# Setup phase reordered: input DMA order and queues, and the interleaving of the R-power chain, the L transposes and splits, and the FR products across all engines

A Trainium2 kernel in raw Bass, reviewed for correctness before it was run.

## The reference

~~~python
import numpy as np
import jax
import jax.numpy as jnp
def _softmax(x, axis=-1):
    return jax.nn.softmax(x, axis=axis)
def _gelu(x):
    return jax.nn.gelu(x, approximate=True)
def _silu(x):
    return jax.nn.silu(x)
def _sigmoid(x):
    return jax.nn.sigmoid(x)
def _layernorm(x, axis=-1, eps=1e-05):
    m = jnp.mean(x, axis=axis, keepdims=True)
    v = jnp.var(x, axis=axis, keepdims=True)
    return (x - m) / jnp.sqrt(v + eps)
def _scatter_add(tgt, idx, src, axis=0):
    return tgt.at[idx].add(src)
def _segment_sum(src, seg, n):
    return jax.ops.segment_sum(src, seg, n)
kernel_name = 'mk_adj_preln_d1_adj_r2_e445af'
def setup_inputs(seed: int=0):
    np.random.seed(seed)
    _w = jnp.asarray
    def _rec_inputs():
        import jax
        import jax.numpy as jnp
        _gk = jax.random.key(seed)
        x = 7.22e-05 + 1 * jax.random.normal(jax.random.fold_in(_gk, 1), (16, 512, 128), jnp.float32)
        _w = (1.0 + jnp.arange(512, dtype=jnp.float32)) ** (-0.5)
        _w = _w / _w.mean()
        _pij = jnp.clip(0.015625 * _w[:, None] * _w[None, :], 0.0, 1.0)
        _a = jax.random.uniform(jax.random.fold_in(_gk, 2), (512, 512)) < _pij
        _a = jnp.logical_or(_a, jnp.swapaxes(_a, -1, -2))
        _a = jnp.logical_or(_a, jnp.eye(512, dtype=bool))
        _af = _a.astype(jnp.float32)
        _af = _af * jax.random.uniform(jax.random.fold_in(_gk, 3), (512, 512), jnp.float32, 0.05, 0.000976562)
        adj = _af
        return (x, adj)
    x, adj = _rec_inputs()
    def _L0_gnn_setup():
        import jax, jax.numpy as jnp
        import numpy as np
        N_STEPS = 8
        SPATIAL_SCALE = 1.0
        key = jax.random.key(seed)
        ks = jax.random.split(key, 6)
        B, N, D = (32, 512, 128)
        x = jax.random.normal(ks[0], (B, N, D), dtype=jnp.float32)
        adj_mx = jax.random.uniform(ks[1], (N, N), dtype=jnp.float32) / N
        alpha_train = jnp.ones((N,), dtype=jnp.float32)
        w = jnp.eye(D, dtype=jnp.float32) + 0.01 * jax.random.normal(ks[2], (D, D), dtype=jnp.float32)
        d = jax.random.uniform(ks[3], (D,), dtype=jnp.float32)
        fc_in_w = jax.random.normal(ks[4], (D, D), dtype=jnp.float32) * (1.0 / np.sqrt(D))
        fc_in_b = jnp.zeros((D,), dtype=jnp.float32)
        return {'x': x, 'adj_mx': adj_mx, 'alpha_train': alpha_train, 'w': w, 'd': d, 'fc_in_w': fc_in_w, 'fc_in_b': fc_in_b, 'vt': 0}
    _L0_gnn_all = _L0_gnn_setup()
    _L0_gnn_in = {k: v for k, v in _L0_gnn_all.items() if k in ('alpha_train', 'w', 'd', 'fc_in_w', 'fc_in_b')}
    del _L0_gnn_all
    return {'x': x, 'adj': adj, 'L0_gnn_alpha_train': _L0_gnn_in['alpha_train'], 'L0_gnn_w': _L0_gnn_in['w'], 'L0_gnn_d': _L0_gnn_in['d'], 'L0_gnn_fc_in_w': _L0_gnn_in['fc_in_w'], 'L0_gnn_fc_in_b': _L0_gnn_in['fc_in_b']}
def reference(x, adj, L0_gnn_alpha_train, L0_gnn_w, L0_gnn_d, L0_gnn_fc_in_w, L0_gnn_fc_in_b):
    import jax
    import jax.numpy as jnp
    def _L0_gnn_ref(x, adj_mx, alpha_train, w, d, fc_in_w, fc_in_b, vt):
        import jax, jax.numpy as jnp
        import numpy as np
        N_STEPS = 8
        SPATIAL_SCALE = 1.0
        x0 = jax.lax.stop_gradient(x)
        h = jnp.einsum('bnd,ed->bne', x, fc_in_w) + fc_in_b
        alph = jax.nn.sigmoid(alpha_train)[:, None]
        d_clamped = jnp.clip(d, 0.0, 1.0)
        w_eff = w * d_clamped @ w.T
        dt = jnp.float32(SPATIAL_SCALE / N_STEPS)
        def euler_step(h, _):
            ax = jnp.einsum('nm,bmd->bnd', adj_mx, h)
            f = alph * 0.5 * (ax - h) + h @ w_eff - h + x0
            return (h + dt * f, None)
        h, _ = jax.lax.scan(euler_step, h, None, length=N_STEPS)
        return h
    h = jnp.maximum(_layernorm(x, axis=-1), 0.0)
    x = x + _L0_gnn_ref(h, adj, L0_gnn_alpha_train, L0_gnn_w, L0_gnn_d, L0_gnn_fc_in_w, L0_gnn_fc_in_b, 0)
    return x
_drawn_inputs = setup_inputs
def setup_inputs(seed=0):
    import zlib
    import numpy as np
    out = dict(_drawn_inputs(seed))
    spreads = {'L0_gnn_alpha_train': (1.0, 0.2), 'L0_gnn_fc_in_b': (0.0, 0.1)}
    factors = {}
    for name, (base, spread) in spreads.items():
        noise = np.random.default_rng([zlib.crc32(name.encode()), seed]).standard_normal(out[name].shape)
        drawn = base * np.exp(spread * noise) if base else spread * noise
        out[name] = jnp.asarray(drawn.astype(out[name].dtype))
    for name, factor in factors.items():
        out[name] = (out[name] * factor).astype(out[name].dtype)
    return out
~~~

## The kernel before

This version passed the check below.

~~~python
from contextlib import ExitStack
from math import comb
import concourse.bass as bass
from concourse import mybir
ALU = mybir.AluOpType
ACT = mybir.ActivationFunctionType
AX = mybir.AxisListType
F32 = mybir.dt.float32
F32R = mybir.dt.float32r
P = 128
STEPS = 8
DT = 1.0 / STEPS
EPS = 1e-5
GB = 4
def build(nc, x, adj, alpha, w, d, fc_w, fc_b, out):
    B, N, D = x.shape
    T = N // P
    G = B // GB
    assert D == P and N == T * P and GB * D == 512 and N == 512 and B == G * GB
    place = {3 * (2 - c) + s: (s, c) for s in range(3) for c in range(3)}
    x_dram = x.rearrange("b (p t) d -> b p (t d)", t=T)
    out_dram = out.rearrange("(g b) (p t) d -> g t p b d", b=GB, t=T)
    adj_dram = adj.rearrange("(p t) m -> t p m", t=T)
    with ExitStack() as ctx:
        def sb(name, shape, dt=F32):
            return ctx.enter_context(nc.sbuf_tensor(name, shape, dt))
        def psum(name, shape):
            return ctx.enter_context(nc.psum_tensor(name, shape, F32))
        def sem(name):
            return ctx.enter_context(nc.semaphore(name))
        def pair(name, shape):
            return sb(name + "_hi", shape, F32R), sb(name + "_lo", shape, F32R)
        xs = sb("xs", [P, B, T, D])
        ident = sb("ident", [P, P])
        ones, unused = sb("ones", [P, 1]), sb("unused", [P, 2])
        binom = sb("binom", [P, STEPS + 1])
        adj_sb = sb("adj_sb", [P, T, N])
        alpha_sb = sb("alpha_sb", [P, T])
        exp_alpha = sb("exp_alpha", [P, T])
        gate = sb("gate", [P, T])
        diag = sb("diag", [P, T])
        L = sb("L", [P, T, T, P])
        L_hi, L_lo = pair("L", [P, T, T, P])
        LT_hi, LT_lo = pair("LT", [P, T, N])
        L2T_hi, L2T_lo = pair("L2T", [P, T, N])
        L3T_hi, L3T_lo = pair("L3T", [P, T, N])
        w_sb = sb("w_sb", [P, P])
        d_sb = sb("d_sb", [P, 1])
        d_clip = sb("d_clip", [P, 1])
        wT = sb("wT", [P, P])
        wTd = sb("wTd", [P, P])
        fc_sb = sb("fc_sb", [P, P])
        b_rows = sb("b_rows", [P, P])
        R = sb("R", [P, STEPS + 1, P])
        C = sb("C", [P, 3, 3 * P])
        C_hi, C_lo = pair("C", [P, 3, 3 * P])
        u_col = sb("u_col", [P, T, 3])
        u_split = sb("u_split", [P, T, P], F32R)
        u_rows = sb("u_rows", [P, N])
        g_raw = sb("g_raw", [P, STEPS + 1])
        g_col = sb("g_col", [P, P])
        g_rows = sb("g_rows", [P, P])
        bias = sb("bias", [P, T * D])
        stats = sb("stats", [P, T, 6])
        halves, halves_apart, apart_sq = sb("halves", [P, T, 2]), sb("halves_apart", [P, T]), sb("apart_sq", [P, T])
        mean = sb("mean", [P, T])
        var_eps, std, rstd0, newton, rstd = (sb(n, [P, T]) for n in ("var_eps", "std", "rstd0", "newton", "rstd"))
        normed = [sb(f"normed{n}", [P, T, D]) for n in range(2)]
        x0 = [pair(f"x0_{n}", [P, T, D]) for n in range(2)]
        srcT = [[pair(f"src{s}T_{n}", [P, N]) for s in range(3)] for n in range(2)]
        q2_hi, q2_lo = pair("q2", [P, T, GB, D])
        g_terms = adj_sb[:].rearrange("p t n -> p (t n)")[:, 0:(STEPS + 1) * P].rearrange("p (k n) -> p k n", n=P)
        r1 = adj_sb[:].rearrange("p t (b d) -> p t b d", b=GB)
        y1_sum = [sb(f"y1_sum{n}", [P, GB * D]) for n in range(2)]
        y1_hi, y1_lo = (a[:].rearrange("p t c q -> p t (c q)") for a in (L_hi, L_lo))
        psW = psum("psW", [P, T, 512])
        psZ = psum("psZ", [P, 2, 512])
        psT = psum("psT", [P, 512])
        psS = psum("psS", [P, 512])
        adj_in = [sem(f"adj_in{t}") for t in range(T)]
        alpha_in, w_in, d_in, fc_in, b_in = (sem(n) for n in ("alpha_in", "w_in", "d_in", "fc_in", "b_in"))
        x_in = [sem(f"x_in{j}") for j in range(GB)]
        zeros_set, ident_set, r0_set, binom_set = (sem(n) for n in ("zeros_set", "ident_set", "r0_set", "binom_set"))
        ones_set, u_zero = sem("ones_set"), sem("u_zero")
        exp_set, gate_chain, gate_set = sem("exp_set"), sem("gate_chain"), sem("gate_set")
        L_scaled, L_set, L_hi_set, L_lo_set = sem("L_scaled"), sem("L_set"), sem("L_hi_set"), sem("L_lo_set")
        LT_done, LT_hi_set, LT_lo_set = sem("LT_done"), sem("LT_hi_set"), sem("LT_lo_set")
        L2T_done, L2T_hi_set, L2T_lo_set = sem("L2T_done"), sem("L2T_hi_set"), sem("L2T_lo_set")
        L3T_done, L3T_hi_set, L3T_lo_set = sem("L3T_done"), sem("L3T_hi_set"), sem("L3T_lo_set")
        d_set, wT_done, wTd_set = sem("d_set"), sem("wT_done"), sem("wTd_set")
        R_done, R_set = sem("R_done"), sem("R_set")
        FR_done, FR_set, C_sum, C_hi_set, C_lo_set = sem("FR_done"), sem("FR_set"), sem("C_sum"), sem("C_hi_set"), sem("C_lo_set")
        g_terms_set, g_raw_set, g_set, g_rows_done, g_rows_set = sem("g_terms_set"), sem("g_raw_set"), sem("g_set"), sem("g_rows_done"), sem("g_rows_set")
        u_chain, u_split_set, u_rows_done, u_rows_set = sem("u_chain"), sem("u_split_set"), sem("u_rows_done"), sem("u_rows_set")
        u_cols_done, bias_done, bias_set = sem("u_cols_done"), sem("bias_done"), sem("bias_set")
        ln_chain, std_set, normed_set, x0_hi_set, x0_lo_set = sem("ln_chain"), sem("std_set"), sem("normed_set"), sem("x0_hi_set"), sem("x0_lo_set")
        xT_done, xT_hi_set, xT_lo_set = sem("xT_done"), sem("xT_hi_set"), sem("xT_lo_set")
        z_done, z_hi_set, z_lo_set = sem("z_done"), sem("z_hi_set"), sem("z_lo_set")
        c_done, q2_lo_set, c_hi_set, c_lo_set, bias_added = sem("c_done"), sem("q2_lo_set"), sem("c_hi_set"), sem("c_lo_set"), sem("bias_added")
        y1_done, y1_sum_set, y1_hi_set, y1_lo_set = sem("y1_done"), sem("y1_sum_set"), sem("y1_hi_set"), sem("y1_lo_set")
        y_done, y_set, stored = sem("y_done"), sem("y_set"), sem("stored")
        WARM_UP = 8
        LN = 9
        LN_VAR = 5
        block = ctx.enter_context(nc.Block())
        @block.sync
        def _(sp):
            sp.dma_start(alpha_sb[:], alpha.rearrange("(p t) -> p t", t=T)).then_inc(alpha_in, 16)
            sp.dma_start(adj_sb[:, 0, :], adj_dram[0]).then_inc(adj_in[0], 16)
            sp.dma_start(w_sb[:], w).then_inc(w_in, 16)
            sp.dma_start(adj_sb[:, 1, :], adj_dram[1]).then_inc(adj_in[1], 16)
            sp.dma_start(d_sb[:], d.rearrange("(p o) -> p o", o=1)).then_inc(d_in, 16)
            for t in range(2, T):
                sp.dma_start(adj_sb[:, t, :], adj_dram[t]).then_inc(adj_in[t], 16)
            for j in range(GB):
                sp.dma_start(xs[:, j, :, :], x_dram[j]).then_inc(x_in[j], 16)
            with sp.Fori(1, G) as g:
                for j in range(GB):
                    sp.wait_ge(x_in[j], 16 * g)
                    sp.dma_start(xs[:, bass.ds(GB * g + j, 1), :, :],
                                 x_dram[bass.ds(GB * g + j, 1)].rearrange("o p n -> (o p) n")).then_inc(x_in[j], 16)
            with sp.Fori(0, G) as g:
                for t in range(T):
                    sp.wait_ge(y_set, T * g + t + 1)
                    sp.dma_start(out_dram[bass.ds(g, 1), t].rearrange("o p b d -> (o p) b d"),
                                 xs[:, bass.ds(GB * g, GB), t, :]).then_inc(stored, 16)
            sp.wait_ge(stored, 16 * G * T)
        @block.gpsimd
        def _(pool):
            nc.gpsimd.memset(ident[:], 0.0).then_inc(zeros_set, 1)
            pool.wait_ge(zeros_set, 1)
            nc.gpsimd.affine_select(out=ident[:], in_=ident[:], compare_op=ALU.not_equal, fill=1.0, base=0,
                                    pattern=[[-1, P]], channel_multiplier=1).then_inc(ident_set, 1)
            pool.wait_ge(ident_set, 1)
            nc.gpsimd.tensor_copy(R[:, STEPS, :], ident[:]).then_inc(r0_set, 1)
            for k in range(STEPS + 1):
                ins = nc.gpsimd.memset(binom[:, k:k + 1], float(comb(STEPS, k)))
            ins.then_inc(binom_set, 1)
            for t in range(T):
                pool.wait_ge(L_hi_set, t + 1)
                nc.gpsimd.tensor_tensor(L_lo[:, t], L[:, t], L_hi[:, t].bitcast(F32), ALU.subtract).then_inc(L_lo_set, 1)
            pool.wait_ge(R_set, 4)
            pool.wait_ge(b_in, 16)
            pool.wait_ge(L_set, T)
            nc.gpsimd.tensor_tensor(g_terms, R[:], b_rows[:].rearrange("p (o n) -> p o n", o=1)
                                    .to_broadcast([P, STEPS + 1, P]), ALU.mult).then_inc(g_terms_set, 1)
            def group(g):
                for j in range(GB):
                    pool.wait_ge(c_lo_set, 2 * (GB * g + j) + 2)
                    xb = xs[:, bass.ds(GB * g + j, 1), :, :].rearrange("p o t d -> p (o t d)")
                    nc.gpsimd.tensor_tensor(xb, xb, bias[:], ALU.add).then_inc(bias_added, 1)
            pool.wait_ge(bias_set, 1)
            with pool.Fori(0, G) as g:
                group(g)
        @block.scalar
        def _(act):
            act.wait_ge(ones_set, 1)
            nc.scalar.activation(unused[:, 0:1], ones[:], ACT.Exp)
            act.dma_start(fc_sb[:], fc_w).then_inc(fc_in, 16)
            act.dma_start(b_rows[:], fc_b.partition_broadcast(P)).then_inc(b_in, 16)
            act.wait_ge(alpha_in, 16)
            nc.scalar.activation(exp_alpha[:], alpha_sb[:], ACT.Exp, scale=-1.0).then_inc(exp_set, 1)
            nc.scalar.activation(unused[:, 1:2], ones[:], ACT.Sqrt)
            def power_of_r(n, lo, hi):
                act.wait_ge(R_done, n)
                nc.scalar.activation(R[:, lo:hi, :], psS[:, 0:(hi - lo) * P], ACT.Copy).then_inc(R_set, 1)
            def split_L(t):
                act.wait_ge(L_set, t + 1)
                nc.scalar.activation(L_hi[:, t], L[:, t], ACT.Copy).then_inc(L_hi_set, 1)
            def power_hi(done, count, hi, hi_set, t):
                act.wait_ge(done, count)
                nc.scalar.activation(hi[:, t, :], psW[:, t, :], ACT.Copy).then_inc(hi_set, 1)
            def fr_scaled(n):
                act.wait_ge(FR_done, n + 1)
                for k in range(3 * n, 3 * n + 3):
                    s, c = place[k]
                    ins = nc.scalar.activation(C[:, s, c * P:(c + 1) * P], psS[:, (k - 3 * n) * P:(k - 3 * n + 1) * P],
                                               ACT.Copy, scale=float(comb(STEPS, k)))
                ins.then_inc(FR_set, 1)
            def deviation(i):
                act.wait_ge(ln_chain, LN * i + LN_VAR)
                nc.scalar.activation(std[:], var_eps[:], ACT.Sqrt).then_inc(std_set, 1)
            def x0_hi(i, n):
                act.wait_ge(normed_set, i + 1)
                if not (isinstance(i, int) and i < 2):
                    act.wait_ge(z_done, 2 * i - 2)
                nc.scalar.activation(x0[n][0][:], normed[n][:], ACT.Relu).then_inc(x0_hi_set, 1)
            def xT_hi(i, n):
                act.wait_ge(xT_done, i + 1)
                nc.scalar.activation(srcT[n][0][0][:], psT[:], ACT.Relu).then_inc(xT_hi_set, 1)
            def z_hi(i, n, s):
                act.wait_ge(z_done, 2 * i + s)
                nc.scalar.activation(srcT[n][s][0][:], psZ[:, s - 1, :], ACT.Copy).then_inc(z_hi_set, 1)
            def c_hi(i, j):
                for h in range(2):
                    act.wait_ge(c_done, 2 * i + h + 1)
                    nc.scalar.activation(q2_hi[:, 2 * h:2 * h + 2, j, :], psW[:, 2 * h:2 * h + 2, 0:P], ACT.Copy)
                    nc.scalar.activation(r1[:, 2 * h:2 * h + 2, j, :], psW[:, 2 * h:2 * h + 2, P:2 * P],
                                         ACT.Copy).then_inc(c_hi_set, 1)
            def y1_hi_part(g):
                for t in range(T):
                    act.wait_ge(y1_sum_set, T * g + t + 1)
                    nc.scalar.activation(y1_hi[:, t], y1_sum[t % 2][:], ACT.Copy).then_inc(y1_hi_set, 1)
            def group(g, last=False):
                xT_hi(GB * g + 2, 0)
                z_hi(GB * g + 2, 0, 1)
                z_hi(GB * g + 2, 0, 2)
                c_hi(GB * g + 1, 1)
                xT_hi(GB * g + 3, 1)
                z_hi(GB * g + 3, 1, 1)
                z_hi(GB * g + 3, 1, 2)
                if not last:
                    deviation(GB * g + 4)
                c_hi(GB * g + 2, 2)
                if not last:
                    x0_hi(GB * g + 4, 0)
                    deviation(GB * g + 5)
                c_hi(GB * g + 3, 3)
                if not last:
                    x0_hi(GB * g + 5, 1)
                    deviation(GB * g + 6)
                    xT_hi(GB * g + 4, 0)
                    z_hi(GB * g + 4, 0, 1)
                    z_hi(GB * g + 4, 0, 2)
                    x0_hi(GB * g + 6, 0)
                    deviation(GB * g + 7)
                y1_hi_part(g)
                if not last:
                    xT_hi(GB * g + 5, 1)
                    z_hi(GB * g + 5, 1, 1)
                    z_hi(GB * g + 5, 1, 2)
                    x0_hi(GB * g + 7, 1)
                    c_hi(GB * g + 4, 0)
            split_L(0)
            power_of_r(1, 7, 8)
            split_L(1)
            split_L(2)
            power_of_r(2, 6, 7)
            split_L(3)
            for t in range(T):
                power_hi(LT_done, 1, LT_hi, LT_hi_set, t)
            power_of_r(3, 4, 6)
            deviation(0)
            x0_hi(0, 0)
            power_hi(L2T_done, 1, L2T_hi, L2T_hi_set, 0)
            power_of_r(4, 0, 4)
            power_hi(L2T_done, 2, L2T_hi, L2T_hi_set, 1)
            fr_scaled(0)
            deviation(1)
            power_hi(L2T_done, 3, L2T_hi, L2T_hi_set, 2)
            fr_scaled(1)
            power_hi(L2T_done, 4, L2T_hi, L2T_hi_set, 3)
            x0_hi(1, 1)
            fr_scaled(2)
            xT_hi(0, 0)
            z_hi(0, 0, 1)
            for t in range(T):
                power_hi(L3T_done, t + 1, L3T_hi, L3T_hi_set, t)
            act.wait_ge(C_sum, STEPS)
            nc.scalar.activation(C_hi[:], C[:], ACT.Copy).then_inc(C_hi_set, 1)
            deviation(2)
            z_hi(0, 0, 2)
            xT_hi(1, 1)
            z_hi(1, 1, 1)
            x0_hi(2, 0)
            z_hi(1, 1, 2)
            deviation(3)
            x0_hi(3, 1)
            c_hi(0, 0)
            with act.Fori(0, G - 1) as g:
                group(g)
            group(G - 1, last=True)
        @block.tensor
        def _(pe):
            def product(o, a, b, start, stop):
                nc.tensor.matmul(o, a[0], b[0], start=start, stop=False)
                nc.tensor.matmul(o, a[0], b[1], start=False, stop=False)
                return nc.tensor.matmul(o, a[1], b[0], start=False, stop=stop)
            def power_tile(b_hi, b_lo, t):
                for k in range(T):
                    ins = product(psW[:, t, :], (L_hi[:, k, t, :], L_lo[:, k, t, :]), (b_hi[:, k, :], b_lo[:, k, :]),
                                  k == 0, k == T - 1)
                return ins
            def transpose_x(i, n):
                pe.wait_ge(normed_set, i + 1)
                if not (isinstance(i, int) and i < 1):
                    pe.wait_ge(xT_lo_set, i)
                for t in range(T):
                    ins = nc.tensor.transpose(psT[:, t * P:(t + 1) * P], normed[n][:, t, :], ident[:])
                ins.then_inc(xT_done, 1)
            def make_z(i, n, s):
                if s == 1:
                    pe.wait_ge(x0_lo_set, i + 1)
                if not (isinstance(i, int) and i < 1):
                    pe.wait_ge(z_lo_set, 2 * i - 2 + s)
                lsT_hi, lsT_lo = (LT_hi, LT_lo) if s == 1 else (L2T_hi, L2T_lo)
                for m in range(T):
                    ins = product(psZ[:, s - 1, :], (x0[n][0][:, m, :], x0[n][1][:, m, :]),
                                  (lsT_hi[:, m, :], lsT_lo[:, m, :]), m == 0, m == T - 1)
                ins.then_inc(z_done, 1)
            def make_c(i, j, n):
                pe.wait_ge(xT_lo_set, i + 1)
                pe.wait_ge(z_lo_set, 2 * i + 2)
                for t in range(T):
                    if t % 2 == 0 and j > 0:
                        pe.wait_ge(c_lo_set, 2 * i - 1 + t // 2)
                    if t % 2 == 0 and j == 0 and not (isinstance(i, int) and i == 0):
                        pe.wait_ge(y_set, i - 2 + t)
                    nodes = slice(t * P, (t + 1) * P)
                    for s in range(3):
                        ins = product(psW[:, t, 0:3 * P], (srcT[n][s][0][:, nodes], srcT[n][s][1][:, nodes]),
                                      (C_hi[:, s, :], C_lo[:, s, :]), s == 0, s == 2)
                    if t % 2 == 1:
                        ins.then_inc(c_done, 1)
            def make_y1(g):
                for t in range(T):
                    if t % 2 == 0:
                        pe.wait_ge(c_lo_set, 2 * GB * g + 2 * GB - 1 + t // 2)
                    nodes = slice(t * P, (t + 1) * P)
                    for m in range(T):
                        if t == 0 and m % 2 == 0:
                            pe.wait_ge(q2_lo_set, 2 * GB * g + 2 * GB - 1 + m // 2)
                        ins = product(psW[:, t, :], (L3T_hi[:, m, nodes], L3T_lo[:, m, nodes]),
                                      (q2_hi[:, m], q2_lo[:, m]), m == 0, m == T - 1)
                    ins.then_inc(y1_done, 1)
            def make_y(g):
                for t in range(T):
                    nodes = slice(t * P, (t + 1) * P)
                    for m in range(T):
                        if t == 0:
                            pe.wait_ge(y1_lo_set, T * g + m + 1)
                        ins = product(psW[:, t, :], (L3T_hi[:, m, nodes], L3T_lo[:, m, nodes]),
                                      (y1_hi[:, m], y1_lo[:, m]), m == 0, m == T - 1)
                    ins.then_inc(y_done, 1)
            def group(g, last=False):
                transpose_x(GB * g + 2, 0)
                make_z(GB * g + 2, 0, 1)
                make_z(GB * g + 2, 0, 2)
                make_c(GB * g + 1, 1, 1)
                transpose_x(GB * g + 3, 1)
                make_z(GB * g + 3, 1, 1)
                make_z(GB * g + 3, 1, 2)
                make_c(GB * g + 2, 2, 0)
                make_c(GB * g + 3, 3, 1)
                if not last:
                    transpose_x(GB * g + 4, 0)
                    make_z(GB * g + 4, 0, 1)
                    make_z(GB * g + 4, 0, 2)
                make_y1(g)
                if not last:
                    transpose_x(GB * g + 5, 1)
                    make_z(GB * g + 5, 1, 1)
                    make_z(GB * g + 5, 1, 2)
                make_y(g)
                if not last:
                    make_c(GB * g + 4, 0, 0)
            def u_times(b_hi, b_lo):
                for n, (b, m) in enumerate([(b, m) for b in (b_hi, b_lo) for m in range(T)]):
                    ins = nc.tensor.matmul(psS[:], u_split[:, m, :], b[:, m, :], start=(n == 0), stop=(n == 2 * T - 1))
                ins.then_inc(u_rows_done, 1)
            def u_columns():
                for t in range(T):
                    ins = nc.tensor.transpose(psS[:, t * P:(t + 1) * P], u_rows[:, t * P:(t + 1) * P], ident[:])
                ins.then_inc(u_cols_done, 1)
            def power_of_r(n, by, lo, hi):
                pe.wait_ge(R_set, n)
                nc.tensor.matmul(psS[:, 0:(hi + 1 - lo) * P], R[:, STEPS - by, :],
                                 R[:, STEPS - hi:STEPS + 1 - lo, :], start=True, stop=True).then_inc(R_done, 1)
            def transpose_l(t):
                pe.wait_ge(L_set, t + 1)
                for m in range(T):
                    ins = nc.tensor.transpose(psW[:, m, t * P:(t + 1) * P], L[:, t, m, :], ident[:])
                if t == T - 1:
                    ins.then_inc(LT_done, 1)
            pe.wait_ge(ident_set, 1)
            for _ in range(WARM_UP):
                nc.tensor.matmul(psZ[:, 0, 0:P], ident[:], ident[:], start=True, stop=True)
            pe.wait_ge(w_in, 16)
            nc.tensor.transpose(psS[:, 0:P], w_sb[:], ident[:]).then_inc(wT_done, 1)
            transpose_l(0)
            pe.wait_ge(wTd_set, 1)
            nc.tensor.matmul(psS[:, 0:P], wTd[:], wT[:], start=True, stop=True).then_inc(R_done, 1)
            transpose_l(1)
            transpose_l(2)
            power_of_r(1, 1, 1, 1)
            transpose_l(3)
            power_of_r(2, 2, 1, 2)
            for k in range(T):
                pe.wait_ge(L_lo_set, k + 1)
                pe.wait_ge(LT_lo_set, k + 1)
                ins = product(psW[:, 0, :], (L_hi[:, k, 0, :], L_lo[:, k, 0, :]), (LT_hi[:, k, :], LT_lo[:, k, :]),
                              k == 0, k == T - 1)
            ins.then_inc(L2T_done, 1)
            power_of_r(3, 4, 1, 4)
            power_tile(LT_hi, LT_lo, 1).then_inc(L2T_done, 1)
            pe.wait_ge(fc_in, 16)
            pe.wait_ge(R_set, 4)
            pe.wait_ge(r0_set, 1)
            for n in range(3):
                if n:
                    power_tile(LT_hi, LT_lo, n + 1).then_inc(L2T_done, 1)
                    pe.wait_ge(FR_set, n)
                nc.tensor.matmul(psS[:, 0:3 * P], fc_sb[:], R[:, 3 * n:3 * n + 3, :], start=True,
                                 stop=True).then_inc(FR_done, 1)
            transpose_x(0, 0)
            make_z(0, 0, 1)
            pe.wait_ge(L2T_lo_set, T)
            power_tile(L2T_hi, L2T_lo, 0).then_inc(L3T_done, 1)
            pe.wait_ge(FR_set, 3)
            pe.wait_ge(u_split_set, 1)
            u_times(LT_hi, LT_lo)
            power_tile(L2T_hi, L2T_lo, 1).then_inc(L3T_done, 1)
            pe.wait_ge(u_rows_set, 1)
            pe.wait_ge(g_set, 1)
            nc.tensor.transpose(psS[:, 0:P], g_col[:], ident[:]).then_inc(g_rows_done, 1)
            power_tile(L2T_hi, L2T_lo, 2).then_inc(L3T_done, 1)
            pe.wait_ge(g_rows_set, 1)
            u_columns()
            power_tile(L2T_hi, L2T_lo, 3).then_inc(L3T_done, 1)
            pe.wait_ge(u_split_set, 2)
            for t in range(T):
                ins = nc.tensor.transpose(psS[:, t * P:(t + 1) * P], u_split[:, t, :].bitcast(F32), ident[:])
            ins.then_inc(u_rows_done, 1)
            make_z(0, 0, 2)
            pe.wait_ge(u_rows_set, 2)
            pe.wait_ge(L3T_lo_set, T)
            u_times(L3T_hi, L3T_lo)
            transpose_x(1, 1)
            make_z(1, 1, 1)
            pe.wait_ge(u_rows_set, 3)
            u_columns()
            make_z(1, 1, 2)
            pe.wait_ge(u_split_set, 3)
            u_times(L3T_hi, L3T_lo)
            pe.wait_ge(C_lo_set, 1)
            make_c(0, 0, 0)
            pe.wait_ge(u_rows_set, 4)
            for t in range(T):
                ins = nc.tensor.matmul(psS[:, t * P:(t + 1) * P], u_rows[:, t * P:(t + 1) * P], g_rows[:],
                                       start=True, stop=True)
            ins.then_inc(bias_done, 1)
            with pe.Fori(0, G - 1) as g:
                group(g)
            group(G - 1, last=True)
        @block.vector
        def _(dve):
            def lo_part(lo, full, hi):
                return nc.vector.tensor_tensor(lo, full, hi.bitcast(F32), ALU.subtract)
            def power_lo(hi_set, hi, lo, lo_set, t):
                dve.wait_ge(hi_set, t + 1)
                lo_part(lo[:, t, :], psW[:, t, :], hi[:, t, :]).then_inc(lo_set, 1)
            def statistics(i, j, g):
                dve.wait_ge(x_in[j], 16 * g + 16)
                xb = xs[:, bass.ds(i, 1), :, :]
                for t in range(T):
                    ins = nc.vector.bn_stats(stats[:, t, :], xb[:, :, t, :].rearrange("p o d -> p (o d)"))
                ins.then_inc(ln_chain, 1)
                dve.wait_ge(ln_chain, LN * i + 1)
                nc.vector.tensor_tensor(halves[:], stats[:, :, 1:3], stats[:, :, 4:6], ALU.add)
                nc.vector.tensor_tensor(halves_apart[:], stats[:, :, 1], stats[:, :, 4],
                                        ALU.subtract).then_inc(ln_chain, 1)
                dve.wait_ge(ln_chain, LN * i + 2)
                nc.vector.tensor_scalar(mean[:], halves[:, :, 0], 0.5, None, ALU.mult)
                nc.vector.tensor_tensor(apart_sq[:], halves_apart[:], halves_apart[:], ALU.mult).then_inc(ln_chain, 1)
                dve.wait_ge(ln_chain, LN * i + 3)
                nc.vector.scalar_tensor_tensor(apart_sq[:], apart_sq[:], D / 4.0, halves[:, :, 1], ALU.mult,
                                               ALU.add).then_inc(ln_chain, 1)
                dve.wait_ge(ln_chain, LN * i + 4)
                nc.vector.tensor_scalar(var_eps[:], apart_sq[:], 1.0 / D, EPS, ALU.mult, ALU.add).then_inc(ln_chain, 1)
            def normalize(i, n):
                dve.wait_ge(std_set, i + 1)
                nc.vector.reciprocal(rstd0[:], std[:]).then_inc(ln_chain, 1)
                dve.wait_ge(ln_chain, LN * i + 6)
                nc.vector.tensor_tensor(newton[:], var_eps[:], rstd0[:], ALU.mult).then_inc(ln_chain, 1)
                dve.wait_ge(ln_chain, LN * i + 7)
                nc.vector.scalar_tensor_tensor(newton[:], newton[:], -0.5, rstd0[:], ALU.mult, ALU.mult).then_inc(ln_chain, 1)
                dve.wait_ge(ln_chain, LN * i + 8)
                nc.vector.scalar_tensor_tensor(rstd[:], newton[:], 1.5, rstd0[:], ALU.add, ALU.mult).then_inc(ln_chain, 1)
                dve.wait_ge(ln_chain, LN * i + 9)
                xb = xs[:, bass.ds(i, 1), :, :]
                if not (isinstance(i, int) and i < 2):
                    dve.wait_ge(xT_done, i - 1)
                    dve.wait_ge(x0_hi_set, i - 1)
                for t in range(T):
                    ins = nc.vector.tensor_scalar(normed[n][:, t, :], xb[:, :, t, :].rearrange("p o d -> p (o d)"),
                                                  mean[:, t:t + 1], rstd[:, t:t + 1], ALU.subtract, ALU.mult)
                ins.then_inc(normed_set, 1)
            def relu_lo(lo, full, hi):
                return nc.vector.scalar_tensor_tensor(lo, full, 0.0, hi.bitcast(F32), ALU.max, ALU.subtract)
            def x0_lo(i, n):
                dve.wait_ge(x0_hi_set, i + 1)
                relu_lo(x0[n][1][:], normed[n][:], x0[n][0][:]).then_inc(x0_lo_set, 1)
            def xT_lo(i, n):
                dve.wait_ge(xT_hi_set, i + 1)
                relu_lo(srcT[n][0][1][:], psT[:], srcT[n][0][0][:]).then_inc(xT_lo_set, 1)
            def z_lo(i, n, s):
                dve.wait_ge(z_hi_set, 2 * i + s)
                lo_part(srcT[n][s][1][:], psZ[:, s - 1, :], srcT[n][s][0][:]).then_inc(z_lo_set, 1)
            def c_lo(i, j):
                for h in range(2):
                    dve.wait_ge(c_hi_set, 2 * i + h + 1)
                    t2 = slice(2 * h, 2 * h + 2)
                    lo_part(q2_lo[:, t2, j, :], psW[:, t2, 0:P], q2_hi[:, t2, j, :]).then_inc(q2_lo_set, 1)
                    xb = xs[:, bass.ds(i, 1), t2, :].rearrange("p o t d -> p (o t) d")
                    nc.vector.tensor_tensor(xb, psW[:, t2, 2 * P:3 * P], xb, ALU.add).then_inc(c_lo_set, 1)
            def y1_lo_tile(g, t):
                dve.wait_ge(y1_hi_set, T * g + t + 1)
                lo_part(y1_lo[:, t], y1_sum[t % 2][:], y1_hi[:, t]).then_inc(y1_lo_set, 1)
            def y1_part(g):
                for t in range(T):
                    dve.wait_ge(y1_done, T * g + t + 1)
                    if t >= 2:
                        dve.wait_ge(y1_lo_set, T * g + t - 1)
                    nc.vector.tensor_tensor(y1_sum[t % 2][:], psW[:, t, :], r1[:, t].rearrange("p b d -> p (b d)"),
                                            ALU.add).then_inc(y1_sum_set, 1)
                    if t:
                        y1_lo_tile(g, t - 1)
                y1_lo_tile(g, T - 1)
            def y_part(g):
                dve.wait_ge(bias_added, GB * g + GB)
                for t in range(T):
                    dve.wait_ge(y_done, T * g + t + 1)
                    xg = xs[:, bass.ds(GB * g, GB), t, :]
                    nc.vector.tensor_tensor(xg, psW[:, t, :].rearrange("p (b d) -> p b d", b=GB), xg,
                                            ALU.add).then_inc(y_set, 1)
            def group(g, last=False):
                xT_lo(GB * g + 2, 0)
                z_lo(GB * g + 2, 0, 1)
                z_lo(GB * g + 2, 0, 2)
                c_lo(GB * g + 1, 1)
                xT_lo(GB * g + 3, 1)
                z_lo(GB * g + 3, 1, 1)
                z_lo(GB * g + 3, 1, 2)
                if not last:
                    statistics(GB * g + 4, 0, g + 1)
                c_lo(GB * g + 2, 2)
                if not last:
                    normalize(GB * g + 4, 0)
                    statistics(GB * g + 5, 1, g + 1)
                    x0_lo(GB * g + 4, 0)
                c_lo(GB * g + 3, 3)
                if not last:
                    normalize(GB * g + 5, 1)
                    statistics(GB * g + 6, 2, g + 1)
                    x0_lo(GB * g + 5, 1)
                    xT_lo(GB * g + 4, 0)
                    z_lo(GB * g + 4, 0, 1)
                    z_lo(GB * g + 4, 0, 2)
                    normalize(GB * g + 6, 0)
                    statistics(GB * g + 7, 3, g + 1)
                    x0_lo(GB * g + 6, 0)
                y1_part(g)
                if not last:
                    xT_lo(GB * g + 5, 1)
                    z_lo(GB * g + 5, 1, 1)
                    z_lo(GB * g + 5, 1, 2)
                    normalize(GB * g + 7, 1)
                    x0_lo(GB * g + 7, 1)
                y_part(g)
                if not last:
                    c_lo(GB * g + 4, 0)
            def split_u(n, block_u):
                dve.wait_ge(u_chain, n)
                o = 32 * block_u
                nc.vector.tensor_copy(u_split[:, :, o:o + 3], u_col[:]).then_inc(u_chain, 1)
                dve.wait_ge(u_chain, n + 1)
                lo_part(u_split[:, :, o + 3:o + 6], u_col[:], u_split[:, :, o:o + 3]).then_inc(u_split_set, 1)
            def add_u_columns(n, lo, hi, first):
                dve.wait_ge(u_chain, n)
                columns = psS[:].rearrange("p (t c) -> p t c", c=P)[:, :, 32 + first:32 + first + 3 + hi - lo]
                nc.vector.tensor_copy(u_col[:, :, lo:hi], columns[:, :, 0:hi - lo]).then_inc(u_chain, 1)
                dve.wait_ge(u_chain, n + 1)
                nc.vector.tensor_tensor(u_col[:, :, lo:hi], columns[:, :, 3:3 + hi - lo], u_col[:, :, lo:hi],
                                        ALU.add).then_inc(u_chain, 1)
            def keep_u_rows(done, block_to, block_from):
                dve.wait_ge(u_rows_done, done)
                to, fr = 32 * block_to, 32 * block_from
                nc.vector.tensor_copy(u_rows[to:to + 6, :], psS[fr:fr + 6, :]).then_inc(u_rows_set, 1)
            def make_l(t):
                dve.wait_ge(adj_in[t], 16)
                nc.vector.tensor_scalar(L[:, t], adj_sb[:, t, :].rearrange("p (q c) -> p c q", c=T), gate[:, t:t + 1],
                                        None, ALU.mult).then_inc(L_scaled, 1)
                dve.wait_ge(L_scaled, t + 1)
                nc.vector.scalar_tensor_tensor(L[:, t, t, :], ident[:], diag[:, t:t + 1], L[:, t, t, :], ALU.mult,
                                               ALU.add).then_inc(L_set, 1)
            def polynomial(i):
                if i:
                    dve.wait_ge(C_sum, i)
                for k in range(STEPS - i):
                    s, c = place[k]
                    block_k = C[:, s, c * P:(c + 1) * P]
                    ins = nc.vector.scalar_tensor_tensor(block_k, R[:, STEPS - i, :], DT * comb(k + i, k), block_k,
                                                         ALU.mult, ALU.add)
                ins.then_inc(C_sum, 1)
            nc.vector.memset(ones[:], 1.0).then_inc(ones_set, 1)
            nc.vector.memset(u_split[:].bitcast(F32), 0.0).then_inc(u_zero, 1)
            nc.vector.memset(u_rows[:], 0.0).then_inc(u_zero, 1)
            nc.vector.memset(g_col[:], 0.0).then_inc(u_zero, 1)
            nc.vector.memset(u_col[:], 1.0).then_inc(u_chain, 1)
            dve.wait_ge(exp_set, 1)
            nc.vector.tensor_scalar(exp_alpha[:], exp_alpha[:], 1.0, None, ALU.add).then_inc(gate_chain, 1)
            dve.wait_ge(gate_chain, 1)
            nc.vector.reciprocal(gate[:], exp_alpha[:]).then_inc(gate_chain, 1)
            dve.wait_ge(gate_chain, 2)
            nc.vector.tensor_scalar(gate[:], gate[:], DT * 0.5, None, ALU.mult).then_inc(gate_chain, 1)
            dve.wait_ge(gate_chain, 3)
            nc.vector.tensor_scalar(diag[:], gate[:], -1.0, 1.0 - DT, ALU.mult, ALU.add).then_inc(gate_set, 1)
            dve.wait_ge(gate_set, 1)
            dve.wait_ge(ident_set, 1)
            make_l(0)
            dve.wait_ge(d_in, 16)
            nc.vector.tensor_scalar(d_clip[:], d_sb[:], 0.0, 1.0, ALU.max, ALU.min).then_inc(d_set, 1)
            dve.wait_ge(wT_done, 1)
            nc.vector.tensor_copy(wT[:], psS[:, 0:P])
            dve.wait_ge(d_set, 1)
            nc.vector.tensor_scalar(wTd[:], psS[:, 0:P], d_clip[:, 0:1], DT, ALU.mult, ALU.mult).then_inc(wTd_set, 1)
            for t in range(1, T):
                make_l(t)
            statistics(0, 0, 0)
            for t in range(T):
                power_lo(LT_hi_set, LT_hi, LT_lo, LT_lo_set, t)
            normalize(0, 0)
            statistics(1, 1, 0)
            x0_lo(0, 0)
            dve.wait_ge(u_chain, 1)
            nc.vector.tensor_reduce(u_col[:, :, 1], L[:].rearrange("p t c q -> p t (c q)"), AX.X,
                                    ALU.add).then_inc(u_chain, 1)
            dve.wait_ge(u_zero, 3)
            split_u(2, 1)
            power_lo(L2T_hi_set, L2T_hi, L2T_lo, L2T_lo_set, 0)
            power_lo(L2T_hi_set, L2T_hi, L2T_lo, L2T_lo_set, 1)
            normalize(1, 1)
            statistics(2, 2, 0)
            power_lo(L2T_hi_set, L2T_hi, L2T_lo, L2T_lo_set, 2)
            power_lo(L2T_hi_set, L2T_hi, L2T_lo, L2T_lo_set, 3)
            x0_lo(1, 1)
            dve.wait_ge(FR_set, 3)
            dve.wait_ge(r0_set, 1)
            polynomial(0)
            polynomial(1)
            dve.wait_ge(g_terms_set, 1)
            nc.vector.tensor_reduce(g_raw[:], g_terms, AX.X, ALU.add).then_inc(g_raw_set, 1)
            dve.wait_ge(g_raw_set, 1)
            dve.wait_ge(binom_set, 1)
            blocks = g_col[:, 0:3 * 32].rearrange("p (n c) -> p n c", c=32)
            for o in (0, 3):
                ins = nc.vector.tensor_tensor(blocks[:, :, o:o + 3], g_raw[:].rearrange("p (n c) -> p n c", c=3),
                                              binom[:].rearrange("p (n c) -> p n c", c=3), ALU.mult)
            ins.then_inc(g_set, 1)
            xT_lo(0, 0)
            z_lo(0, 0, 1)
            polynomial(2)
            power_lo(L3T_hi_set, L3T_hi, L3T_lo, L3T_lo_set, 0)
            keep_u_rows(1, 1, 1)
            polynomial(3)
            power_lo(L3T_hi_set, L3T_hi, L3T_lo, L3T_lo_set, 1)
            dve.wait_ge(g_rows_done, 1)
            nc.vector.tensor_copy(g_rows[:], psS[:, 0:P]).then_inc(g_rows_set, 1)
            polynomial(4)
            power_lo(L3T_hi_set, L3T_hi, L3T_lo, L3T_lo_set, 2)
            dve.wait_ge(u_cols_done, 1)
            add_u_columns(3, 2, 3, 1)
            split_u(5, 1)
            for i in range(5, STEPS):
                polynomial(i)
            power_lo(L3T_hi_set, L3T_hi, L3T_lo, L3T_lo_set, 3)
            keep_u_rows(2, 0, 1)
            dve.wait_ge(C_hi_set, 1)
            lo_part(C_lo[:], C[:], C_hi[:]).then_inc(C_lo_set, 1)
            z_lo(0, 0, 2)
            keep_u_rows(3, 1, 1)
            xT_lo(1, 1)
            z_lo(1, 1, 1)
            dve.wait_ge(u_cols_done, 2)
            add_u_columns(6, 0, 3, 0)
            split_u(8, 2)
            normalize(2, 0)
            statistics(3, 3, 0)
            z_lo(1, 1, 2)
            x0_lo(2, 0)
            keep_u_rows(4, 2, 2)
            normalize(3, 1)
            x0_lo(3, 1)
            c_lo(0, 0)
            dve.wait_ge(bias_done, 1)
            nc.vector.tensor_copy(bias[:], psS[:]).then_inc(bias_set, 1)
            with dve.Fori(0, G - 1) as g:
                group(g)
            group(G - 1, last=True)
_INS = ["x", "adj", "L0_gnn_alpha_train", "L0_gnn_w", "L0_gnn_d", "L0_gnn_fc_in_w", "L0_gnn_fc_in_b"]
def kernel(**inputs):
    import numpy as np
    import concourse.bacc as bacc
    from concourse.bass_utils import run_bass_kernel_spmd
    nc = bacc.Bacc("TRN2", target_bir_lowering=False, num_devices=1)
    arrays, args = {}, []
    for name in _INS:
        a = np.ascontiguousarray(inputs[name])
        arrays[f"in_{name}"] = a
        args.append(nc.dram_tensor(f"in_{name}", a.shape, mybir.dt.from_np(a.dtype), kind="ExternalInput").ap())
    args.append(nc.dram_tensor("out_0", arrays["in_x"].shape, F32, kind="ExternalOutput").ap())
    build(nc, *args)
    r = run_bass_kernel_spmd(nc, [arrays], core_ids=[0])
    return r.results[0]["out_0"]
~~~

## The change

The change shortens the serial prologue before the group loop. It loads `w` and `d` first, with `d` on the scalar queue, so that the small chain w → wT → R, R², … R⁸ runs while the adjacency is still arriving. The L transposes and L splits are then slotted between and after the links of that chain, the three fc·R products come after it, before and between the first L2T tiles, and fewer warm-up matmuls are issued. The arithmetic and the steady-state loop are unchanged.

~~~diff
--- before.py
+++ after.py
@@ -98,20 +98,17 @@
         z_done, z_hi_set, z_lo_set = sem("z_done"), sem("z_hi_set"), sem("z_lo_set")
         c_done, q2_lo_set, c_hi_set, c_lo_set, bias_added = sem("c_done"), sem("q2_lo_set"), sem("c_hi_set"), sem("c_lo_set"), sem("bias_added")
         y1_done, y1_sum_set, y1_hi_set, y1_lo_set = sem("y1_done"), sem("y1_sum_set"), sem("y1_hi_set"), sem("y1_lo_set")
         y_done, y_set, stored = sem("y_done"), sem("y_set"), sem("stored")
-        WARM_UP = 8
+        WARM_UP = 5
         LN = 9
         LN_VAR = 5
         block = ctx.enter_context(nc.Block())
         @block.sync
         def _(sp):
+            sp.dma_start(w_sb[:], w).then_inc(w_in, 16)
             sp.dma_start(alpha_sb[:], alpha.rearrange("(p t) -> p t", t=T)).then_inc(alpha_in, 16)
-            sp.dma_start(adj_sb[:, 0, :], adj_dram[0]).then_inc(adj_in[0], 16)
-            sp.dma_start(w_sb[:], w).then_inc(w_in, 16)
-            sp.dma_start(adj_sb[:, 1, :], adj_dram[1]).then_inc(adj_in[1], 16)
-            sp.dma_start(d_sb[:], d.rearrange("(p o) -> p o", o=1)).then_inc(d_in, 16)
-            for t in range(2, T):
+            for t in range(T):
                 sp.dma_start(adj_sb[:, t, :], adj_dram[t]).then_inc(adj_in[t], 16)
             for j in range(GB):
                 sp.dma_start(xs[:, j, :, :], x_dram[j]).then_inc(x_in[j], 16)
             with sp.Fori(1, G) as g:
@@ -141,8 +138,9 @@
                 nc.gpsimd.tensor_tensor(L_lo[:, t], L[:, t], L_hi[:, t].bitcast(F32), ALU.subtract).then_inc(L_lo_set, 1)
             pool.wait_ge(R_set, 4)
             pool.wait_ge(b_in, 16)
             pool.wait_ge(L_set, T)
+            pool.wait_ge(r0_set, 1)
             nc.gpsimd.tensor_tensor(g_terms, R[:], b_rows[:].rearrange("p (o n) -> p o n", o=1)
                                     .to_broadcast([P, STEPS + 1, P]), ALU.mult).then_inc(g_terms_set, 1)
             def group(g):
                 for j in range(GB):
@@ -153,8 +151,9 @@
             with pool.Fori(0, G) as g:
                 group(g)
         @block.scalar
         def _(act):
+            act.dma_start(d_sb[:], d.rearrange("(p o) -> p o", o=1)).then_inc(d_in, 16)
             act.wait_ge(ones_set, 1)
             nc.scalar.activation(unused[:, 0:1], ones[:], ACT.Exp)
             act.dma_start(fc_sb[:], fc_w).then_inc(fc_in, 16)
             act.dma_start(b_rows[:], fc_b.partition_broadcast(P)).then_inc(b_in, 16)
@@ -230,29 +229,31 @@
                     z_hi(GB * g + 5, 1, 1)
                     z_hi(GB * g + 5, 1, 2)
                     x0_hi(GB * g + 7, 1)
                     c_hi(GB * g + 4, 0)
+            power_of_r(1, 7, 8)
+            power_of_r(2, 6, 7)
             split_L(0)
-            power_of_r(1, 7, 8)
+            power_of_r(3, 4, 6)
             split_L(1)
             split_L(2)
-            power_of_r(2, 6, 7)
+            power_of_r(4, 0, 4)
+            power_hi(LT_done, 1, LT_hi, LT_hi_set, 0)
+            power_hi(LT_done, 1, LT_hi, LT_hi_set, 1)
             split_L(3)
-            for t in range(T):
-                power_hi(LT_done, 1, LT_hi, LT_hi_set, t)
-            power_of_r(3, 4, 6)
+            power_hi(LT_done, 1, LT_hi, LT_hi_set, 2)
+            power_hi(LT_done, 1, LT_hi, LT_hi_set, 3)
+            fr_scaled(0)
             deviation(0)
+            power_hi(L2T_done, 1, L2T_hi, L2T_hi_set, 0)
+            fr_scaled(1)
             x0_hi(0, 0)
-            power_hi(L2T_done, 1, L2T_hi, L2T_hi_set, 0)
-            power_of_r(4, 0, 4)
             power_hi(L2T_done, 2, L2T_hi, L2T_hi_set, 1)
-            fr_scaled(0)
+            fr_scaled(2)
             deviation(1)
             power_hi(L2T_done, 3, L2T_hi, L2T_hi_set, 2)
-            fr_scaled(1)
             power_hi(L2T_done, 4, L2T_hi, L2T_hi_set, 3)
             x0_hi(1, 1)
-            fr_scaled(2)
             xT_hi(0, 0)
             z_hi(0, 0, 1)
             for t in range(T):
                 power_hi(L3T_done, t + 1, L3T_hi, L3T_hi_set, t)
@@ -376,33 +377,37 @@
             for _ in range(WARM_UP):
                 nc.tensor.matmul(psZ[:, 0, 0:P], ident[:], ident[:], start=True, stop=True)
             pe.wait_ge(w_in, 16)
             nc.tensor.transpose(psS[:, 0:P], w_sb[:], ident[:]).then_inc(wT_done, 1)
-            transpose_l(0)
             pe.wait_ge(wTd_set, 1)
             nc.tensor.matmul(psS[:, 0:P], wTd[:], wT[:], start=True, stop=True).then_inc(R_done, 1)
+            power_of_r(1, 1, 1, 1)
+            transpose_l(0)
+            power_of_r(2, 2, 1, 2)
             transpose_l(1)
             transpose_l(2)
-            power_of_r(1, 1, 1, 1)
+            power_of_r(3, 4, 1, 4)
             transpose_l(3)
-            power_of_r(2, 2, 1, 2)
+            def fr_product(n):
+                pe.wait_ge(R_set, 4)
+                if n:
+                    pe.wait_ge(FR_set, n)
+                nc.tensor.matmul(psS[:, 0:3 * P], fc_sb[:], R[:, 3 * n:3 * n + 3, :], start=True,
+                                 stop=True).then_inc(FR_done, 1)
+            pe.wait_ge(fc_in, 16)
+            pe.wait_ge(r0_set, 1)
+            fr_product(0)
             for k in range(T):
                 pe.wait_ge(L_lo_set, k + 1)
                 pe.wait_ge(LT_lo_set, k + 1)
                 ins = product(psW[:, 0, :], (L_hi[:, k, 0, :], L_lo[:, k, 0, :]), (LT_hi[:, k, :], LT_lo[:, k, :]),
                               k == 0, k == T - 1)
             ins.then_inc(L2T_done, 1)
-            power_of_r(3, 4, 1, 4)
+            fr_product(1)
             power_tile(LT_hi, LT_lo, 1).then_inc(L2T_done, 1)
-            pe.wait_ge(fc_in, 16)
-            pe.wait_ge(R_set, 4)
-            pe.wait_ge(r0_set, 1)
-            for n in range(3):
-                if n:
-                    power_tile(LT_hi, LT_lo, n + 1).then_inc(L2T_done, 1)
-                    pe.wait_ge(FR_set, n)
-                nc.tensor.matmul(psS[:, 0:3 * P], fc_sb[:], R[:, 3 * n:3 * n + 3, :], start=True,
-                                 stop=True).then_inc(FR_done, 1)
+            fr_product(2)
+            power_tile(LT_hi, LT_lo, 2).then_inc(L2T_done, 1)
+            power_tile(LT_hi, LT_lo, 3).then_inc(L2T_done, 1)
             transpose_x(0, 0)
             make_z(0, 0, 1)
             pe.wait_ge(L2T_lo_set, T)
             power_tile(L2T_hi, L2T_lo, 0).then_inc(L3T_done, 1)
@@ -596,8 +601,14 @@
             nc.vector.memset(u_split[:].bitcast(F32), 0.0).then_inc(u_zero, 1)
             nc.vector.memset(u_rows[:], 0.0).then_inc(u_zero, 1)
             nc.vector.memset(g_col[:], 0.0).then_inc(u_zero, 1)
             nc.vector.memset(u_col[:], 1.0).then_inc(u_chain, 1)
+            dve.wait_ge(d_in, 16)
+            nc.vector.tensor_scalar(d_clip[:], d_sb[:], 0.0, 1.0, ALU.max, ALU.min).then_inc(d_set, 1)
+            dve.wait_ge(wT_done, 1)
+            nc.vector.tensor_copy(wT[:], psS[:, 0:P])
+            dve.wait_ge(d_set, 1)
+            nc.vector.tensor_scalar(wTd[:], psS[:, 0:P], d_clip[:, 0:1], DT, ALU.mult, ALU.mult).then_inc(wTd_set, 1)
             dve.wait_ge(exp_set, 1)
             nc.vector.tensor_scalar(exp_alpha[:], exp_alpha[:], 1.0, None, ALU.add).then_inc(gate_chain, 1)
             dve.wait_ge(gate_chain, 1)
             nc.vector.reciprocal(gate[:], exp_alpha[:]).then_inc(gate_chain, 1)
@@ -606,16 +617,9 @@
             dve.wait_ge(gate_chain, 3)
             nc.vector.tensor_scalar(diag[:], gate[:], -1.0, 1.0 - DT, ALU.mult, ALU.add).then_inc(gate_set, 1)
             dve.wait_ge(gate_set, 1)
             dve.wait_ge(ident_set, 1)
-            make_l(0)
-            dve.wait_ge(d_in, 16)
-            nc.vector.tensor_scalar(d_clip[:], d_sb[:], 0.0, 1.0, ALU.max, ALU.min).then_inc(d_set, 1)
-            dve.wait_ge(wT_done, 1)
-            nc.vector.tensor_copy(wT[:], psS[:, 0:P])
-            dve.wait_ge(d_set, 1)
-            nc.vector.tensor_scalar(wTd[:], psS[:, 0:P], d_clip[:, 0:1], DT, ALU.mult, ALU.mult).then_inc(wTd_set, 1)
-            for t in range(1, T):
+            for t in range(T):
                 make_l(t)
             statistics(0, 0, 0)
             for t in range(T):
                 power_lo(LT_hi_set, LT_hi, LT_lo, LT_lo_set, t)
~~~

## The check

The check is the build for the chip, then a run in the instruction-level simulator with its race detector on. The run must end, and the outputs must be finite and agree with the reference within bounds. The ways it can end:

A. it passes
B. a data race: two accesses to the same memory (SBUF, PSUM or DRAM) that nothing orders, a PSUM bank conflict among them
C. a semaphore race: a wait that different increments can meet, or an increment or clear that is not ordered with a wait and can change what the wait sees
D. deadlock or hang: instructions wait on each other for ever, whether the build finds the cycle, the simulator stops, or the run times out
E. NaN or inf turns up in an output or on the way
F. wrong values: finite, but they differ from the reference by more than the check allows
G. a read of memory that was never written or still holds another tile's data, or an access out of bounds
H. the build refuses the kernel: no space, an operand or instruction that the hardware rules do not allow, or a check of the builder such as low-precision accumulation
I. the chip stops the program with an error

## The review, before the run

The edit only moves setup work, so the risks are the shared bank `psS`, the banks of `psW`, and wait cycles among the reordered in-order streams.

**psS (one bank, reused by every link).**
- The w transpose is read by DVE for `wT` and `wTd`. PE's next write is behind `pe.wait_ge(wTd_set, 1)`.
- Power matmuls: `R_done` goes 1, 2, 3, 4. ACT evacuates each at the matching count and raises `R_set`. PE's `power_of_r(1..3)` wait for `R_set` 1, 2, 3 before overwriting.
- `fr_product(0)` waits for `R_set` 4, which follows ACT's read of all four column blocks.
- `fr_product(1)` and `(2)` wait for `FR_set` 1 and 2. `u_times(LT_hi, LT_lo)` still sits behind `FR_set` 3.
- No write can overtake a reader, and PE never writes this bank while another engine reads it.

**R contents.** `R[7]`=R, `R[6]`=R², `R[4:6]`=[R⁴,R³] and `R[0:4]`=[R⁸..R⁵] come from the same operands as before. `R[8]` comes from Pool. PE and DVE wait for `r0_set`, and Pool now waits for it too before `g_terms`.

**psW (bank t per tile).**
- The transposes fill columns t of all four banks. `LT_done` rises only on the last transpose of `transpose_l(3)`, and nothing reads the banks earlier.
- L2T tile 0 overwrites bank 0 only after `LT_lo_set` ≥ 1. DVE's low part follows ACT's high part through `LT_hi_set`, so both readers are finished.
- By k=3 PE has seen `LT_lo_set` 4, so tiles 1–3 are free. ACT and DVE reads of banks 1–3 during tile 0 touch other banks.
- L3T tile 0 still waits for `L2T_lo_set` 4.

**L_hi and L_lo.** `split_L(3)` now follows two LT evacuations. Those need `transpose_l(3)`, which needs `L_set` 4 and `R_set` 3. Neither needs `split_L(3)`. Pool then delivers `L_lo_set` 4, which PE needs only at k=3 of L2T tile 0.

**Deadlock walk, the place that deserves the least trust.**
- DVE now blocks on `d_in` and `wT_done` before the gate computation. `d_in` is the first ACT instruction, and `wT_done` needs only `ident_set` and `w_in`. `ones_set` was raised earlier, so ACT is not held.
- ACT blocks on `R_done` 1 and 2 before `split_L(0)`. PE supplies both without any L.
- ACT `power_of_r(3)` needs `R_done` 3. PE reaches it after `transpose_l(0)`, which needs only `make_l(0)`.
- ACT `power_of_r(4)` needs `transpose_l(1)` and `(2)`, which depend on DVE alone.
- ACT `fr_scaled(0)` needs `FR_done` 1, which PE issues before L2T tile 0. `deviation(0)` needs DVE `statistics(0,0,0)`, which DVE runs before its LT low parts.
- ACT `power_hi(L2T 0)` needs `L2T_done` 1, so PE needs `LT_lo_set` 4. ACT has already raised all four `LT_hi_set`.
- `fr_scaled(1)` precedes `x0_hi(0,0)`. PE's `fr_product(1)` needs only `FR_set` 1. `normalize(0,0)` needs `std_set` 1, already given.
- `fr_scaled(2)` precedes `deviation(1)`. PE needs `FR_set` 2, already given. `deviation(1)` needs `ln_chain` 14 from `statistics(1,1,0)`, which follows `normalize(0,0)`.
- DVE's `normalize(1,1)`, L2T low parts 2 and 3 and `x0_lo(1,1)` meet ACT's producers in the same order. From `xT_hi(0,0)` on the streams are as before.

**adj_sb reuse as g_terms.** Pool still waits for `L_set` 4, after DVE's last adjacency read. Starting earlier against `R_set` 4 is harmless.

**std, var_eps.** `normalize(i)` waits for `std_set` before the next `statistics` overwrites `var_eps`. `deviation(i+1)` waits for the chain count that follows the reciprocal.

**Same-engine chains.** d_clip → wTd keeps `d_set`. The `wT` copy remains ordered ahead of `wTd_set`, as in the passing version. `tensor_reduce` over `L` is ordered through `L_set` → `LT_done` → `LT_hi_set`.

**Inputs and warm-up.** Each of the moved loads has its own semaphore and its wait is still there. Five warm-ups into `psZ` are never read, and `make_z` begins with start=True.

**Numerics, shapes, space.** Operands, dtypes and buffers are unchanged.

Chances: A 95%, B 2%, C 0.5%, D 1.5%, E 0.2%, F 0.3%, G 0.2%, H 0.2%, I 0.1%.

Forecast: A

## The result

The version passed the check.

## An earlier try

An earlier version of this change failed with a data race:

~~~text
RaceCondition: Single-core race (core 0)
READ(R) without proper synchronization with prior op WRITE(R) which is Pool instruction #8, but this READ is only synchronized with Pool instructions through #7.
Prior Instruction I-201 :  PL TensorCopy wait:S[ident_set]>=1 out=[dt.float32@R_set+1024:[[1152, 128], [1, 128]]] in=[dt.float32@ident_set:[[128, 128], [1, 128]]]  update:S[r0_set]++1
Current Instruction I-222 :  PL TensorTensor wait:S[L_set]>=4 out=[dt.float32@adj_sb_set:[[2048, 128], [1, 1152]]] in=[dt.float32@R_set:[[1152, 128], [1, 1152]], dt.float32@b_rows_set:[[128, 128], [0, 9], [1, 128]]] op=AluOpType.mult  update:S[g_terms_set]++1
~~~

From that version to this one:

~~~diff
--- before.py
+++ after.py
@@ -139,6 +139,7 @@
             pool.wait_ge(R_set, 4)
             pool.wait_ge(b_in, 16)
             pool.wait_ge(L_set, T)
+            pool.wait_ge(r0_set, 1)
             nc.gpsimd.tensor_tensor(g_terms, R[:], b_rows[:].rearrange("p (o n) -> p o n", o=1)
                                     .to_broadcast([P, STEPS + 1, P]), ALU.mult).then_inc(g_terms_set, 1)
             def group(g):
@@ -252,7 +253,6 @@
             power_hi(L2T_done, 3, L2T_hi, L2T_hi_set, 2)
             power_hi(L2T_done, 4, L2T_hi, L2T_hi_set, 3)
             x0_hi(1, 1)
-            fr_scaled(2)
             xT_hi(0, 0)
             z_hi(0, 0, 1)
             for t in range(T):
~~~

## Which parts matter

Each of these was run through the same check:

- the change without its part at lines 108 to 145 (from `sp.dma_start(alpha_sb[:], alpha.rearrange("(p t) -> p t", t=T)).then_i`) of the kernel before: failed with a data race ("RaceCondition: Single-core race (core 0) / WRITE(d_sb) without proper synchronization with prior op READ(d_sb) which is DVE instruction #6, but this WRITE is only synchronized with DVE instructions through #0. The current op is SDMA packets on HWDGE queue of SP (qSPDynamicHW) engines 0,1,2,3,4,5,6,7,8,9,10,11,12,13,14,15 (#4 on engine 0). / Prior Instruction I-1641 : DVE TensorScalarPtr wait:S[d_in]>=16 out=[dt.float32@d_clip_set:[[1, 128], [1, 1]]] in=[dt.float32@d_sb_set:[[1, 128], [1, 1]], 0, 1] op0=AluOpType.max reverse0=False op1=AluOpType.min rever")
- the change without its part at lines 394 to 404 (from `power_of_r(3, 4, 1, 4)`) of the kernel before: failed with a data race ("PsumBankConflict: PSUM bank conflict (core 0): PE WRITE(psS) and the earlier Activation READ(psS) both use PSUM bank 7, partitions 0-31, and nothing orders them: the earlier instruction is Activation instruction #21 and engine PE is only synchronized with Activation instructions through #18. Two engines may not access one 2048-byte PSUM bank within the same 32-partition quadrant at the same time, reads included and whether or not their bytes overlap (here partitions 0-127 on Activation and 0-127 on PE): the bank is one single-ported RAM per partition and")
- the change without its part at lines 600 to 617 (from `dve.wait_ge(exp_set, 1)`) of the kernel before: passed the check

## Why

The edit changes no arithmetic and no buffer. What could break is ordering that the old sequence supplied by accident.

**Pool's read of R.** `g_terms` reads all nine blocks of `R`. Pool wrote `R[:, STEPS, :]` itself, and a later Pool read still needs a semaphore path to that write.

The old code had an indirect path. ACT's `power_of_r(4, 0, 4)` stood after `power_hi(L2T_done, 1, L2T_hi, L2T_hi_set, 0)`. PE's L2T tile 0 waited for `L_lo_set` 4, which Pool raises after its `R` copy. So `R_set` 4 implied that the copy was done.

The new order raises `R_set` 4 before any L2T work, so that path is gone. The earlier try shows this: the TensorTensor was synchronized only "through #7" and the TensorCopy is #8. Here `pool.wait_ge(r0_set, 1)` states the dependency directly. It cannot block for ever, because Pool's own copy precedes it.

**psS.** Here each of these PE writes waits for the preceding reader's semaphore:
- `power_of_r(n, …)` waits for `R_set` n.
- `fr_product(0)` waits for `R_set` 4.
- `fr_product(1)` and `fr_product(2)` wait for `FR_set` 1 and 2.

The run without lines 394 to 404 kept the old block in its place, after the moved `power_of_r(3, 4, 1, 4)`, `fr_product(0)` and tile 0. At the place of `fr_product(1)` it issued a second `power_of_r(3, 4, 1, 4)`, whose wait for `R_set` 3 was already met. The tool reports PE ordered through Activation #18 and a conflict with #21.

Counting ACT's three DMA starts and its activations from one, #18 is the evacuation of LT bank 3 and #21 is the last read in `fr_scaled(0)`. In the passing code, `pe.wait_ge(FR_set, n)` stands at that point.

**A second fr_scaled(2).** The earlier try also held a second `fr_scaled(2)`, after `x0_hi(1, 1)`. `FR_set` 3 would already have released DVE's `polynomial(0)` and PE's `u_times`, while ACT was still to reread `psS` and rewrite three blocks of `C`. The repair removed that call. No run shown holds that call without the race on `R`, which is the one the tool reported.

**d_sb.** The load moved to ACT's queue, and the SP copy had to go. The run that left out lines 108 to 145 had both loads, and SP's write raced with DVE's read into `d_clip`. That part also spans the Pool wait, so this run says nothing more about the wait or the load order.

**Wait cycles.** The streams agree at the tight point:
- ACT raises all four `LT_hi_set` before `fr_scaled(0)`.
- PE issues `fr_product(0)` before L2T tile 0, whose loop needs `LT_lo_set` 4.
- PE issues `fr_product(1)` after that tile.

Had ACT's `fr_scaled(1)` been placed before `power_hi(LT_done, 1, LT_hi, LT_hi_set, 3)`, ACT would wait for `FR_done` 2, which PE issues after the tile-0 loop. That loop would wait for a low part that needs ACT's later evacuation (not run).

**DVE order.** The run without lines 600 to 617 kept the gate work and `make_l(0)` ahead of the `wT` chain and passed. Hoisting `d_clip`, `wT` and `wTd` is therefore not needed for correctness.

The evidence does not settle whether the prologue became shorter, or what the duplicate `fr_scaled(2)` alone would have reported.

## On a chip

The pass says nothing about the time gained, nor about whether five warm-up matmuls serve as well as eight. The Trainium skill, "TensorE: Matmul & The Clock Gate", ties the clock to a free-running activity window of about 3.4 µs rather than to a count of matmuls; no chip run is shown.

## The review in hindsight

The forecast was right, and one step that the runs bear out is the `psS` ledger: "`fr_product(1)` and `(2)` wait for `FR_set` 1 and 2". The run that kept the old PE block conflicted at exactly the bank which those waits guard.

One omission is real. The review noted "Pool now waits for it too before `g_terms`" and later said "Starting earlier against `R_set` 4 is harmless" in its `adj_sb` paragraph. That holds for `adj_sb` through `L_set` 4, but the review did not say that for the read of `R` it holds only because of the new wait. It never asked why the old code could do without the wait.

Following `R_set` 4 back in the old ACT order, through `power_hi(L2T_done, 1, …)` to PE's `L_lo_set` wait, would have shown the lost path and marked the new wait as load-bearing. The review named the deadlock walk as the place that deserved the least trust; the earlier try failed at this read of `R` instead.

## What to carry to other kernels

When an instruction is moved earlier, list what its old semaphore count implied transitively, because a consumer may have relied on that route for an unrelated write. Check an engine's own earlier writes as well: here Pool's read of Pool's copy needed its own wait once the route was gone. When work moves to another queue or another place in a stream, confirm that the old copy is deleted, since a leftover load or matmul raced in the runs above.
